# A change to a kernel

A Trainium2 kernel in raw Bass for eight cores. Each change is traced through the code before it is run; then its result is given, and at the end why.

## The inputs

From the reference program:

~~~python
kernel_name = 'mk_sandwich_d1_jaxref_1024_8476a2'
~~~

The reference program's inputs, by name, type and shape, before any split over the cores:

~~~text
L0_attn_x: float32 [2, 8192, 1024]
L0_attn_wq: float32 [1024, 1024]
L0_attn_wk: float32 [1024, 1024]
L0_attn_wv: float32 [1024, 1024]
L0_attn_wg: float32 [1024, 1024]
L0_attn_wo: float32 [1024, 1024]
L0_ffn_gate_w: float32 [16, 1024]
L0_ffn_gate_b: float32 [16]
L0_ffn_We1: float32 [16, 1024, 512]
L0_ffn_be1: float32 [16, 512]
L0_ffn_We2: float32 [16, 512, 1024]
L0_ffn_be2: float32 [16, 1024]
L0_ffn_We3: float32 [16, 1024, 512]
L0_ffn_be3: float32 [16, 512]
L0_ffn_ws1: float32 [1024, 1024]
L0_ffn_bs1: float32 [1024]
L0_ffn_ws2: float32 [1024, 1024]
L0_ffn_bs2: float32 [1024]
L0_ffn_ws3: float32 [1024, 1024]
L0_ffn_bs3: float32 [1024]
~~~

## The kernel

This version passes the check below. Parts that the changes do not touch are left out, as marked.

~~~python
import numpy as np
import ml_dtypes
from contextlib import ExitStack
import concourse.bass as bass
import concourse.mybir as mybir
from concourse.bass_utils import run_bass_kernel_spmd
F32 = mybir.dt.float32
BF16 = mybir.dt.bfloat16
U32 = mybir.dt.uint32
I32 = mybir.dt.int32
AF = mybir.ActivationFunctionType
ALU = mybir.AluOpType
AX = mybir.AxisListType
NCORE = 8
B, S, D = 2, 8192, 1024
H, DH = 16, 64
TCORE = S * B // NCORE
NT = TCORE // 128
PRE = 3 * TCORE
NPT = PRE // 128
E, INTER = 16, 512
EPS = 1e-5
ROPE_BASE = 10000.0
SBUF_BASE = 16512
SBUF_END = 229376
WNAMES = ("wq", "wk", "wv", "wg", "wo")
XR = 6
OWN_CASTS, SHARED_CASTS = (0, 2, 4, 6, 8, 10), (1, 5, 9)
YR = 6
BIG = 1.0e30
NRT = TCORE * 2 // 256 + E - 1
NCOL = 2 * NRT
WROW = 12 * D
class Arena:
    def __init__(self, nc, base=SBUF_BASE):
        self.nc = nc
        self.off = base
        self.hi = base
    def alloc(self, name, shape, dtype, align=64):
        per_part = int(np.prod(shape[1:])) * mybir.dt.size(dtype)
        self.off = (self.off + align - 1) // align * align
        t = self.nc.alloc_sbuf_tensor_at(name, list(shape), dtype, offset=self.off)
        self.off += per_part
        self.hi = max(self.hi, self.off)
        assert self.off <= SBUF_END, f"SBUF overflow at {name}: {self.off}"
        return t
def build_nc():
    nc = bass.Bass("TRN2", target_bir_lowering=False)
    def din(name, shape, dt=F32):
        return nc.dram_tensor(name, list(shape), dt, kind="ExternalInput").ap()
    x_own = din("x_own", [TCORE, D])
    x_pre = din("x_pre", [PRE, D])
    w_in = {n: din(n, [128, 8, D]) for n in WNAMES}
    gate_w = din("gate_w", [128, 8, E])
    gate_b = din("gate_b", [128, E])
    wexp = din("wexp", [E * 128, 12, D])
    bexp = din("bexp", [E * 128, 8])
    be2 = din("be2", [E + 1, D])
    wshr = din("wshr", [128, 24, D])
    bs1, bs3 = din("bs1", [128, 8]), din("bs3", [128, 8])
    ident_in = din("ident_in", [128, 128], BF16)
    cos_own = din("cos_own", [128, NT, DH])
    sin_own = din("sin_own", [128, NT, DH])
    cos_pre_h = din("cos_pre", [128, NPT, DH], BF16)
    sin_pre_h = din("sin_pre", [128, NPT, DH], BF16)
    cmask_h = din("cmask", [128, 128], BF16)
    vdec_own_h = din("vdec_own", [128, NT, H])
    dec_own_h = din("dec_own", [128, NT, H])
    tri_h, one_h = din("tri", [128, 128], BF16), din("ones", [128, 128], BF16)
    iota_h, pcol_h = din("iota", [128, 128], BF16), din("pcol", [128, 1])
    order_h = din("order", [128, 2 * NT])
    below_h = din("below", [128, E, E])
    tileno_h, steps_h = din("tileno", [128, NRT]), din("steps", [128, 8])
    rev16_h = din("rev16", [128, E])
    rev4_h = din("rev4", [128, 4])
    vdec_h = din("vdec", [128, NPT, H])
    out_t = nc.dram_tensor("out", [TCORE, D], F32, kind="ExternalOutput").ap()
    x2d = nc.dram_tensor("x2d", [TCORE, D], BF16, kind="Internal").ap()
    wxbf = nc.dram_tensor("wxbf", [E * 128, WROW], BF16, kind="Internal").ap()
    wsbf = nc.dram_tensor("wsbf", [128, 24, D], BF16, kind="Internal").ap()
    ysc = nc.dram_tensor("ysc", [2 * TCORE, D], F32, kind="Internal").ap()
    xscr = nc.dram_tensor("xscr", [TCORE, D], F32, kind="Internal").ap()
    A = Arena(nc)
    ident = A.alloc("ident", [128, 128], BF16)
    tri_sb = A.alloc("tri_sb", [128, 128], BF16)
    one_sb = A.alloc("one_sb", [128, 128], BF16)
    iota_sb = A.alloc("iota_sb", [128, 128], BF16)
    pcol = A.alloc("pcol", [128, 1], F32)
    order_sb = A.alloc("order_sb", [128, 2 * NT], F32)
    below_sb = A.alloc("below_sb", [128, E, E], F32)
    tileno = A.alloc("tileno", [128, NRT], F32)
    steps = A.alloc("steps", [128, 8], F32)
    widx = A.alloc("widx", [128, NRT], U32)
    tokx = A.alloc("tokx", [128, NCOL], U32)
    ydst = A.alloc("ydst", [128, NCOL], U32)
    wgt = A.alloc("wgt", [128, 2, NT], F32)
    combine_fm = A.alloc("combine_fm", [E + 1, TCORE], BF16)
    gb_bcast = A.alloc("gb_bcast", [128, E], F32)
    bs1T = A.alloc("bs1T", [128, 8], F32)
    bs3T = A.alloc("bs3T", [128, 8], F32)
    be2_sb = A.alloc("be2_sb", [E + 1, D], BF16)
    gateT = A.alloc("gateT", [128, 8, E], BF16)
    bw = A.alloc("bw", [128, 3, 8], F32)
    Xln2_fm = A.alloc("Xln2_fm", [128, 8, TCORE], BF16)
    pre_top = A.off
    A.off = nc.lookup_mloc(Xln2_fm).addr
    cos_pre_sb = A.alloc("cos_pre_sb", [128, NPT, DH], BF16)
    sin_pre_sb = A.alloc("sin_pre_sb", [128, NPT, DH], BF16)
    vdec_sb = A.alloc("vdec_sb", [128, NPT, H], F32)
    k_pre = A.alloc("k_pre", [128, 2, D], BF16)
    v_pre = A.alloc("v_pre", [128, 2, D], BF16)
    assert A.off <= pre_top
    A.off = pre_top
    rev16 = A.alloc("rev16", [128, E], F32)
    rev4 = A.alloc("rev4", [128, 4], F32)
    mhalf = A.alloc("mhalf", [128, 1], F32)
# ... lines 117 to 151 left out
    def at(tile):
        return nc.lookup_mloc(tile).addr
    A.off = route_base
    GT = {n: A.alloc(f"gt_{n}", [128, NT, E], F32) for n in ("p", "s", "a", "b", "c", "d")}
    GS = {n: A.alloc(f"gs_{n}", [128, NT, 4], F32) for n in ("m1", "m2", "gs", "k", "w")}
    GC = {n: A.alloc(f"gc_{n}", [128, NT, 1], F32) for n in ("r", "m", "f")}
# ... lines 158 to 160 left out
    before = A.alloc("before", [128, 1 + NT, E], BF16)
# ... lines 162 to 180 left out
    assert A.off <= SBUF_END, A.off
    ws1 = nc.alloc_sbuf_tensor_at("ws1", [128, 8, D], BF16, offset=at(wT["wq"]))
    ws3 = nc.alloc_sbuf_tensor_at("ws3", [128, 8, D], BF16, offset=at(wT["wk"]))
    ws2 = nc.alloc_sbuf_tensor_at("ws2", [128, 8, D], BF16, offset=at(wT["wv"]))
    hs = nc.alloc_sbuf_tensor_at("hs", [128, 8, TCORE], BF16, offset=at(wT["wg"]))
    A.off = ffn_base
    wring = [A.alloc("wring0", [128, WROW], BF16), A.alloc("wring1", [128, WROW], BF16),
             nc.alloc_sbuf_tensor_at("wring2", [128, WROW], BF16, offset=at(ws1))]
    Xg = A.alloc("Xg", [128, 3, 2, D], BF16)
    XgT = A.alloc("XgT", [128, 2, 8, 256], BF16)
# ... lines 191 to 200 left out
    assert A.off <= at(hr)
    su_s = h1s.ap().rearrange("p a n -> p (a n)").rearrange("p (a n) -> p a n", n=512)
    pT = nc.alloc_psum_tensor("pT", [128, 8, 128], BF16)
    pA = nc.alloc_psum_tensor("pA", [128, 512], F32)
    pB = nc.alloc_psum_tensor("pB", [128, 512], F32)
    pQT = nc.alloc_psum_tensor("pQT", [128, 8, 128], BF16)
    pKT = nc.alloc_psum_tensor("pKT", [128, 8, 128], BF16)
    pS0 = nc.alloc_psum_tensor("pS0", [128, 512], F32)
    pS1 = nc.alloc_psum_tensor("pS1", [128, 512], F32)
    pO = nc.alloc_psum_tensor("pO", [128, 512], F32)
    pQT_f = pQT.ap().rearrange("p c n -> p (c n)").bitcast(F32)
    pKT_f = pKT.ap().rearrange("p c n -> p (c n)").bitcast(F32)
    UB = (pA[:, :], pB[:, :], pS0[:, :], pS1[:, :])
    SUP = ((pS0[:, :], pS1[:, :]), (pA[:, :], pB[:, :]))
    YBANK = (pO[:, :], pKT_f)
    PA, PS = (pA, pB), (pS0, pS1)
    pR = pQT_f
    ROT = ((pA[:, :], pB[:, :]), (pS0[:, :], pS1[:, :]), (pO[:, :], pKT_f))
    def bank_pair(t, k):
        return ROT[(7 * t + k) % 3]
# ... lines 221 to 225 left out
    out_tt = out_t.rearrange("(t p) d -> p t d", p=128)
    NX = NPT + NT
    PT = (pT, pQT)
    PR = (pO[:, :], pKT_f)
    tuse = {}
    for t in range(NT + 1):
        for what, tt in (("m", t - 1), ("x", t - 2), ("q", t), ("k", t), ("T", t + 1)):
            if 0 <= tt < NT:
                tuse[what, tt] = len(tuse) + 1
    tuse["x", NT - 1] = len(tuse) + 1
    with ExitStack() as ctx:
        def sem(name):
            return ctx.enter_context(nc.semaphore(name))
        s_ident, s_const, s_pre = sem("ld_ident"), sem("ld_const"), sem("ld_pretables")
        s_w = {n: sem(f"w_{n}") for n in WNAMES}
        s_gw, s_castb = sem("w_gate"), sem("cast_be2")
        s_x = tuple(sem(f"ld_x{i}") for i in range(XR))
        s_spill = tuple(sem(f"spill{i}") for i in range(XR))
        s_set, s_dv, s_pl = sem("dve_setup"), sem("dve_chain"), sem("pool_chain")
        s_bn, s_var, s_nmr, s_xln = sem("bn_done"), sem("ln_var"), sem("ln_nmr"), sem("xln_ready")
        s_xT, s_xfm = sem("xln_tr"), sem("xlnfm_ready")
        s_k0, s_kev0, s_kev1 = sem("k_half0"), sem("k_half0_read"), sem("k_half1_read")
        s_v0, s_vev0 = sem("v_half0"), sem("v_half0_read")
        s_pk, s_pv, s_rope, s_vev = sem("k_done"), sem("v_done"), sem("rope_done"), sem("v_ready")
        s_ps, s_rev = sem("pre_state"), sem("R_evicted")
        s_oq, s_ok, s_ov, s_og = sem("own_q"), sem("own_k"), sem("own_v"), sem("own_g")
        s_oqr, s_okr, s_ove, s_oge = sem("own_q_read"), sem("own_k_read"), sem("own_v_ready"), sem("own_g_read")
        s_qtm, s_ktm, s_gbf = sem("q_rotated"), sem("k_rotated"), sem("g_scaled")
        s_tb, s_tbe = sem("tbank_written"), sem("tbank_evicted")
        s_sc, s_msk, s_o, s_m = sem("scores"), sem("masked_ready"), sem("o_done"), sem("m_ready")
        s_st, s_rbd = sem("state_mm"), sem("R_bd_ready")
        s_wo, s_ap, s_u = sem("wo_done"), sem("ln2_applied"), sem("u_ready")
        s_bn2, s_var2, s_nmr2 = sem("ln2_bn"), sem("ln2_var"), sem("ln2_nmr")
        s_bn3, s_var3, s_nmr3, s_x2 = sem("ln3_bn"), sem("ln3_var"), sem("ln3_nmr"), sem("x2_tm")
        s_gl, s_gmx, s_gexp, s_comb = sem("gate_logits"), sem("gate_max"), sem("gate_exp"), sem("comb_ready")
        s_ct, s_cev = sem("comb_tr"), sem("combine_ready")
        s_xc, s_sc_ws, s_x2d = sem("expert_cast"), sem("shared_cast"), sem("x2_stored")
        s_ws = tuple(sem(f"ws{i}") for i in (1, 3, 2))
        s_su1, s_su3, s_sus, s_suev = sem("su_h1"), sem("su_h3"), sem("su_silu"), sem("su_ready")
        s_cho, s_rank, s_inv = sem("chosen_ready"), sem("rank_mm"), sem("invert_mm")
        s_hot, s_wix, s_tok = sem("hot_ready"), sem("widx_ready"), sem("tok_ready")
        s_wg = tuple(sem(f"wgather{i}") for i in range(3))
        s_xg = tuple(sem(f"xgather{i}") for i in range(3))
        s_xgT, s_xga, s_xgd = sem("xg_tr"), sem("xgT_half0"), sem("xgT_half1")
        s_u1, s_u3, s_sil, s_h = sem("up1"), sem("up3"), sem("silu_done"), sem("h_ready")
        s_y, s_ye0, s_ye1 = sem("y_mm"), sem("y_half0"), sem("y_half1")
        s_ysc = tuple(sem(f"y_scatter{i}") for i in range(4))
        s_z, s_zr, s_acc, s_yl = sem("z_mm"), sem("z_read"), sem("acc_ready"), tuple(sem(f"ld_y{i}") for i in range(YR))
        s_ul = tuple(sem(f"ld_u{i}") for i in range(8))
        s_bn4, s_var4, s_nmr4, s_ap4 = sem("ln4_bn"), sem("ln4_var"), sem("ln4_nmr"), sem("ln4_applied")
        s_out, s_ost = sem("out_ready"), tuple(sem(f"st_out{i}") for i in range(3))
        block = ctx.enter_context(nc.Block())
        @block.sync
        def _(sp):
            for i in range(3):
                sp.dma_start(out=xtile[:, i, :], in_=x_pre_t[:, i, :]).then_inc(s_x[i], 16)
            sp.dma_start(out=ident[:, :], in_=ident_in[:, :]).then_inc(s_ident, 16)
            sp.dma_start(out=cos_pre_sb[:, :, :], in_=cos_pre_h[:, :, :]).then_inc(s_pre, 16)
            sp.dma_start(out=sin_pre_sb[:, :, :], in_=sin_pre_h[:, :, :]).then_inc(s_pre, 16)
            sp.dma_start(out=vdec_sb[:, :, :], in_=vdec_h[:, :, :]).then_inc(s_pre, 16)
            for i in range(3, XR):
                sp.dma_start(out=xtile[:, i, :], in_=x_pre_t[:, i, :]).then_inc(s_x[i], 16)
            sp.dma_start(out=cos_own_sb[:, :, :], in_=cos_own[:, :, :]).then_inc(s_const, 16)
            sp.dma_start(out=sin_own_sb[:, :, :], in_=sin_own[:, :, :]).then_inc(s_const, 16)
            sp.dma_start(out=cmask_sb[:, :], in_=cmask_h[:, :]).then_inc(s_const, 16)
            sp.dma_start(out=vdo_sb[:, :, :], in_=vdec_own_h[:, :, :]).then_inc(s_const, 16)
            sp.dma_start(out=dco_sb[:, :, :], in_=dec_own_h[:, :, :]).then_inc(s_const, 16)
            sp.dma_start(out=gb_bcast[:, :], in_=gate_b[:, :]).then_inc(s_const, 16)
            sp.dma_start(out=tri_sb[:, :], in_=tri_h[:, :]).then_inc(s_const, 16)
            sp.dma_start(out=one_sb[:, :], in_=one_h[:, :]).then_inc(s_const, 16)
            sp.dma_start(out=iota_sb[:, :], in_=iota_h[:, :]).then_inc(s_const, 16)
            sp.dma_start(out=pcol[:, :], in_=pcol_h[:, :]).then_inc(s_const, 16)
            sp.dma_start(out=order_sb[:, :], in_=order_h[:, :]).then_inc(s_const, 16)
            sp.dma_start(out=below_sb[:, :, :], in_=below_h[:, :, :]).then_inc(s_const, 16)
            sp.dma_start(out=tileno[:, :], in_=tileno_h[:, :]).then_inc(s_const, 16)
            sp.dma_start(out=steps[:, :], in_=steps_h[:, :]).then_inc(s_const, 16)
            sp.dma_start(out=bs1T[:, :], in_=bs1[:, :]).then_inc(s_const, 16)
            sp.dma_start(out=bs3T[:, :], in_=bs3[:, :]).then_inc(s_const, 16)
            sp.dma_start(out=rev16[:, :], in_=rev16_h[:, :]).then_inc(s_const, 16)
            sp.dma_start(out=rev4[:, :], in_=rev4_h[:, :]).then_inc(s_const, 16)
            for i in range(XR, NPT + XR):
                sp.wait_ge(s_xln, i - XR + 1)
                src = x_pre_t[:, i, :] if i < NPT else x_own_t[:, i - NPT, :]
                sp.dma_start(out=xtile[:, i % XR, :], in_=src).then_inc(s_x[i % XR], 16)
            for t in range(NT):
                b = (NPT + t) % XR
                if t == NT - 2:
                    sp.wait_ge(s_sc_ws, 48)
                    sp.wait_ge(s_oq, 2 * NT)
                    sp.dma_start(out=ws1[:, :, :], in_=wsbf[:, 0:8, :]).then_inc(s_ws[0], 16)
                    sp.wait_ge(s_ok, 2 * NT)
                    sp.dma_start(out=ws3[:, :, :], in_=wsbf[:, 8:16, :]).then_inc(s_ws[1], 16)
                    sp.wait_ge(s_ov, 2 * NT)
                    sp.dma_start(out=ws2[:, :, :], in_=wsbf[:, 16:24, :]).then_inc(s_ws[2], 16)
                sp.wait_ge(s_x2, t + 1)
                sp.dma_start(out=x2d_t[:, t, :], in_=x2_bf[:, :]).then_inc(s_x2d, 16)
                sp.dma_start(out=xscr_t[:, t, :], in_=xtile[:, b, :]).then_inc(s_spill[b], 16)
                if t + XR < NT:
                    sp.wait_ge(s_spill[b], 16 * (t // XR + 1))
                    sp.dma_start(out=xtile[:, b, :], in_=x_own_t[:, t + XR, :]).then_inc(s_x[b], 16)
            for t in range(NT - XR, NT):
                sp.wait_ge(s_spill[(NPT + t) % XR], 16 * (t // XR + 1))
            def u_load(t):
                if t >= 8:
                    sp.wait_ge(s_out, t - 7)
                sp.dma_start(out=uring[:, (t + 4) % 8, :], in_=xscr_t[:, t, :]).then_inc(s_ul[t % 8], 16)
            sp.wait_ge(s_su3, 32)
            for t in range(4):
                u_load(t)
            for r in range(4):
                sp.wait_ge(s_ysc[r], 16 * ((NCOL - r + 3) // 4))
            for t in range(NT):
                if t >= YR:
                    sp.wait_ge(s_acc, t - YR + 1)
                sp.dma_start(out=ya[:, t % YR, :], in_=ysc_t[:, 0, t, :]).then_inc(s_yl[t % YR], 16)
                sp.dma_start(out=yb[:, t % YR, :], in_=ysc_t[:, 1, t, :]).then_inc(s_yl[t % YR], 16)
                if 2 <= t and t + 2 < NT:
                    u_load(t + 2)
            for k in range(3):
                sp.wait_ge(s_ost[k], 16 * len(range(k, NT, 3)))
        @block.gpsimd
        def _(pool):
            chain = [0]
            def wload(n):
                for c in range(2):
                    pool.dma_start(out=wT[n][:, 4 * c:4 * c + 4, :], in_=w_in[n][:, 4 * c:4 * c + 4, :]).then_inc(s_w[n], 16)
            def rsqrt(slot, done):
                pool.tensor_scalar(ve[:, slot, :], mv[:, slot, 1:2], EPS, None, ALU.add).then_inc(s_pl, 1)
                pool.wait_ge(s_pl, chain[0] + 1)
                pool.tensor_tensor(rstd[:, slot, :], ve[:, slot, :], mhalf[:, :], ALU.pow).then_inc(s_pl, 1)
                pool.wait_ge(s_pl, chain[0] + 2)
                chain[0] += 2
                pool.tensor_scalar(nmr[:, slot, :], mv[:, slot, 0:1], rstd[:, slot, :], -1.0, ALU.mult,
                                   ALU.mult).then_inc(done, 1)
            def ln1(i):
                pool.wait_ge(s_var, i + 1)
                if i >= 4:
                    pool.wait_ge(s_xln, i - 3)
                rsqrt(i % 4, s_nmr)
            wx3 = wxbf.rearrange("r (c d) -> r c d", d=D)
            def expert_cast(e):
                pool.dma_start(out=wx3[e * 128:(e + 1) * 128, :, :], in_=wexp[e * 128:(e + 1) * 128, :, :]).then_inc(s_xc, 16)
            wload("wk")
            wload("wv")
            pool.wait_ge(s_set, 3)
            for i in range(3):
                ln1(i)
            for n in ("wq", "wg", "wo"):
                wload(n)
            pool.dma_start(out=gateT[:, :, :], in_=gate_w[:, :, :]).then_inc(s_gw, 16)
            pool.dma_start(out=be2_sb[:, :], in_=be2[:, :]).then_inc(s_castb, 16)
            for i in range(3, NPT + 2):
                ln1(i)
                if i % 4 == 1 and i < 45:
                    expert_cast((i - 5) // 4)
            pool.wait_ge(s_const, 16 * 18)
            for t in range(NT + 1):
                if t + 2 < NT:
                    ln1(NPT + t + 2)
                if t > 0:
                    pool.wait_ge(s_var2, t)
                    if t > 2:
                        pool.wait_ge(s_ap, 2 * (t - 2))
                    rsqrt(4 + (t - 1) % 2, s_nmr2)
                    pool.wait_ge(s_var3, t)
                    if t > 2:
                        pool.wait_ge(s_x2, t - 2)
                    rsqrt(6 + (t - 1) % 2, s_nmr3)
                if t in OWN_CASTS:
                    expert_cast(10 + OWN_CASTS.index(t))
                elif t in SHARED_CASTS:
                    c = 8 * SHARED_CASTS.index(t)
                    pool.dma_start(out=wsbf[:, c:c + 8, :], in_=wshr[:, c:c + 8, :]).then_inc(s_sc_ws, 16)
                if t < NT:
                    pool.wait_ge(s_oge, 2 * t + 2)
                    if t > 0:
                        pool.wait_ge(s_m, 2 * t)
                    pool.tensor_tensor(g_bf.ap().rearrange("p (h d) -> p h d", d=DH),
                                       g_f.ap().rearrange("p (h d) -> p h d", d=DH),
                                       dco_sb[:, t, :][:, :, None].broadcast_to([128, H, DH]), ALU.mult).then_inc(s_gbf, 1)
            off = bass.IndirectOffsetOnAxis
            last_row, last_y = pool.to_reg(E * 128 - 1), pool.to_reg(2 * TCORE - 1)
            def weights(j):
                pool.indirect_dma_start(out=wring[j % 3][:, :], out_offset=None, in_=wxbf[:, :],
                                        in_offset=off(ap=widx[:, j:j + 1], axis=0),
                                        bounds_check=last_row, oob_is_err=False).then_inc(s_wg[j % 3], 16)
                pool.indirect_dma_start(out=bw[:, j % 3, :], out_offset=None, in_=bexp[:, :],
                                        in_offset=off(ap=widx[:, j:j + 1], axis=0),
                                        bounds_check=last_row, oob_is_err=False).then_inc(s_wg[j % 3], 16)
            def tokens(j):
                for a in range(2):
                    pool.indirect_dma_start(out=Xg[:, j % 3, a, :], out_offset=None, in_=x2d[:, :],
                                            in_offset=off(ap=tokx[:, 2 * j + a:2 * j + a + 1], axis=0)).then_inc(s_xg[j % 3], 16)
            pool.wait_ge(s_xc, 16 * E)
            pool.wait_ge(s_x2d, 16 * NT)
            for t in range(NT - XR, NT):
                pool.wait_ge(s_spill[(NPT + t) % XR], 16 * (t // XR + 1))
            pool.wait_ge(s_tok, 1)
            for j in range(2):
                weights(j)
                tokens(j)
            pool.wait_ge(s_su3, 32)
            weights(2)
            tokens(2)
            for j in range(NRT):
                if j + 3 < NRT:
                    pool.wait_ge(s_y, 4 * (j + 1))
                    pool.wait_ge(s_h, 4 * (j + 1))
                    pool.wait_ge(s_wg[j % 3], 32 * (j // 3 + 1))
# ... lines 435 to 437 left out
                for a in range(2):
# ... lines 439 to 441 left out
                    if n >= 4:
                        pool.wait_ge(s_ysc[n % 4], 16 * (n // 4))
                    pool.indirect_dma_start(out=ysc[:, :], out_offset=off(ap=ydst[:, n:n + 1], axis=0),
                                            in_=Yb[:, n % 4, :], in_offset=None,
                                            bounds_check=last_y, oob_is_err=False).then_inc(s_ysc[n % 4], 16)
# ... lines 447 to 452 left out
        def _(pe):
            pe.wait_ge(s_ident, 16)
            def tr8(src, bank):
                for ch in range(8):
                    last = pe.transpose(bank[:, ch, :], src[:, ch * 128:(ch + 1) * 128], ident[:, :])
                return last
            def half(wname, xf, bank, hf):
                for ch in range(8):
                    last = pe.matmul(bank, xf[:, ch * 128:(ch + 1) * 128],
                                     wT[wname][:, ch, hf * 512:(hf + 1) * 512], start=(ch == 0), stop=(ch == 7))
                return last
            def pre_T(i):
                pe.wait_ge(s_xln, i + 1)
                if i >= 2:
                    pe.wait_ge(s_xfm, i - 1)
                tr8(xln_bf[:, i % 2, :], PT[i % 2]).then_inc(s_xT, 1)
            def pre_S(i):
                pe.wait_ge(s_rope, i + 1)
                pe.wait_ge(s_vev, i + 1)
                for j in range(8):
                    last = pe.matmul(PR[j // 4][:, (j % 4) * 128:(j % 4 + 1) * 128],
                                     k_pre[:, i % 2, j * 128:(j + 1) * 128], v_pre[:, i % 2, j * 128:(j + 1) * 128],
                                     start=(i == 0 and j % 4 == 0), stop=(i == NPT - 1), skip_group_check=True)
                last.then_inc(s_ps, 1)
            pre_T(0)
# ... lines 478 to 502 left out
            def to_tbank(what, t, src, bank=pT):
                n = tuse[what, t]
                if n > 1:
                    pe.wait_ge(s_tbe, n - 1)
                else:
                    pe.wait_ge(s_xfm, NPT + 1)
                tr8(src, bank).then_inc(s_tb, 1)
            def wo_half(t, xf, hf):
                half("wo", xf, bank_pair(t + 1, 2)[hf], hf).then_inc(s_wo, 1)
            def attend(t):
                sb, ob = bank_pair(t, 5), bank_pair(t, 6)
                def scores(jj):
                    for j in range(4 * jj, 4 * jj + 4):
                        for r in range(2):
                            last = pe.matmul(sb[r][:, (j % 4) * 128:(j % 4 + 1) * 128], kT[r * 64:(r + 1) * 64, j, :],
                                             qT[r * 64:(r + 1) * 64, j, :], start=(j % 4 == 0), stop=True,
                                             skip_group_check=True)
                            if j % 4 == 3:
                                last.then_inc(s_sc, 1)
                def values(g4):
                    pe.wait_ge(s_msk, 4 * t + g4 + 1)
                    for jj in range(4):
                        h = 8 * (g4 // 2) + 2 * jj + g4 % 2
                        last = pe.matmul(ob[g4 // 2][:, (h % 8) * DH:(h % 8 + 1) * DH], masked[:, g4, jj * 128:(jj + 1) * 128],
                                         v_tm[:, h * DH:(h + 1) * DH], start=False, stop=True, skip_group_check=True)
                    last.then_inc(s_o, 1)
# ... lines 529 to 540 left out
                if t + 1 < NT:
                    for h in range(H):
                        j, r = h // 2, h % 2
                        last = pe.matmul(pR[r * 64:(r + 1) * 64, j * DH:(j + 1) * DH], k_tm[:, h * DH:(h + 1) * DH],
                                         v_tm[:, h * DH:(h + 1) * DH], start=(t == 0 and j == 0), stop=(t == NT - 2),
                                         skip_group_check=True)
                    last.then_inc(s_st, 1)
                values(2)
                values(3)
            for t in range(NT):
                xf = xlnfm[:, t % 2, :]
                pe.wait_ge(s_xfm, NPT + 1) if t == 0 else pe.wait_ge(s_tbe, tuse["T", t])
                for hf in range(2):
                    if t > 0:
                        pe.wait_ge(s_oge, 2 * t - 1 + hf)
                    else:
                        pe.wait_ge(s_kev0 if hf == 0 else s_kev1, NPT)
                    half("wq", xf, bank_pair(t, 0)[hf], hf).then_inc(s_oq, 1)
                if t > 0:
                    pe.wait_ge(s_m, 2 * t)
                    to_tbank("m", t - 1, m_tm)
                for hf in range(2):
                    if t > 0:
                        pe.wait_ge(s_msk, 4 * t - 1 + hf)
                    else:
                        pe.wait_ge(s_vev0 if hf == 0 else s_vev, NPT)
                    half("wk", xf, bank_pair(t, 1)[hf], hf).then_inc(s_ok, 1)
                if t > 1:
                    pe.wait_ge(s_x2, t - 1)
                    to_tbank("x", t - 2, x2_bf)
                if t > 0:
                    pe.wait_ge(s_tbe, tuse["m", t - 1])
                    wo_half(t - 1, mT.ap().rearrange("p c n -> p (c n)"), 0)
                    wo_half(t - 1, mT.ap().rearrange("p c n -> p (c n)"), 1)
                pe.wait_ge(s_qtm, t + 1)
                to_tbank("q", t, q_tm)
                for hf in range(2):
                    pe.wait_ge(s_oqr, 2 * t + 1 + hf)
                    half("wv", xf, bank_pair(t, 3)[hf], hf).then_inc(s_ov, 1)
                pe.wait_ge(s_ktm, t + 1)
                to_tbank("k", t, k_tm)
                for hf in range(2):
                    pe.wait_ge(s_okr, 2 * t + 1 + hf)
                    half("wg", xf, bank_pair(t, 4)[hf], hf).then_inc(s_og, 1)
                if t + 1 < NT:
                    pe.wait_ge(s_xln, NPT + t + 2)
                    to_tbank("T", t + 1, xln_bf[:, (t + 1) % 2, :])
                if t == 0:
                    pe.wait_ge(s_rev, 4)
                attend(t)
            pe.wait_ge(s_m, 2 * NT)
            to_tbank("m", NT - 1, m_tm)
            pe.wait_ge(s_x2, NT - 1)
            to_tbank("x", NT - 2, x2_bf)
            pe.wait_ge(s_tbe, tuse["m", NT - 1])
            wo_half(NT - 1, mT.ap().rearrange("p c n -> p (c n)"), 0)
            wo_half(NT - 1, mT.ap().rearrange("p c n -> p (c n)"), 1)
            def logits(t):
                for ch in range(8):
                    last = pe.matmul(pKT_f[:, t * E:(t + 1) * E], Xln2_fm[:, ch, t * 128:(t + 1) * 128], gateT[:, ch, :],
                                     start=(ch == 0), stop=(ch == 7))
                return last
            def shared_up(c):
                blk, o = divmod(c, 8)
                if c >= 2:
                    pe.wait_ge(s_suev, c - 1)
                for w, bank, done in ((ws1, SUP[c % 2][0], s_su1), (ws3, SUP[c % 2][1], s_su3)):
                    for ch in range(8):
                        last = pe.matmul(bank, w[:, ch, o * 128:(o + 1) * 128], Xln2_fm[:, ch, blk * 512:(blk + 1) * 512],
                                         start=(ch == 0), stop=(ch == 7))
                    last.then_inc(done, 1)
            pe.wait_ge(s_ws[0], 16)
            pe.wait_ge(s_ws[1], 16)
            pe.wait_ge(s_tbe, tuse["x", NT - 2])
            shared_up(0)
            pe.wait_ge(s_ap, 2 * NT)
            shared_up(1)
            pe.wait_ge(s_gw, 16)
            for t in range(NT - 1):
                logits(t)
            pe.wait_ge(s_x2, NT)
            to_tbank("x", NT - 1, x2_bf)
            shared_up(2)
            pe.wait_ge(s_tbe, tuse["x", NT - 1])
            logits(NT - 1).then_inc(s_gl, 1)
            for c in range(3, 10):
                shared_up(c)
            pe.wait_ge(s_cho, 1)
            flat = "p t e -> p (t e)"
            pe.matmul(pO[:, 0:NT * E], tri_sb[:, :], chosen.ap().rearrange(flat), start=True, stop=False)
            pe.matmul(pO[:, 0:NT * E], one_sb[:, :], before[:, 0:NT, :].rearrange(flat), start=False, stop=True)
            pe.matmul(pO[:, NT * E:NT * E + E], one_sb[:, :], before[:, NT, :], start=True, stop=True).then_inc(s_rank, 1)
            pe.wait_ge(s_comb, 1)
            for k, bank in enumerate((pT, pQT)):
                for tt in range(8):
                    last = pe.transpose(bank[0:E + 1, tt, :], comb_t[:, 8 * k + tt, :], ident[:, :])
                last.then_inc(s_ct, 1)
            for c in range(10, 18):
                shared_up(c)
            pe.wait_ge(s_hot, 1)
            for q in range(2 * NT):
                last = pe.matmul(pKT_f[:, 0:2 * NCOL], rowhot[:, q, :], colval[:, q, :, :].rearrange("p v n -> p (v n)"),
                                 start=(q == 0), stop=(q == 2 * NT - 1))
            last.then_inc(s_inv, 1)
            for c in range(18, 32):
                shared_up(c)
            def tokens_T(j):
                pe.wait_ge(s_xg[j % 3], 32 * (j // 3 + 1))
                if j > 0:
                    pe.wait_ge(s_xga, j)
                    pe.wait_ge(s_xgd, j)
                for a, bank in enumerate((pT, pQT)):
                    tr8(Xg[:, j % 3, a, :], bank).then_inc(s_xgT, 1)
            pe.wait_ge(s_cev, 2)
            tokens_T(0)
            for j in range(NRT):
                w = wring[j % 3]
                pe.wait_ge(s_wg[j % 3], 32 * (j // 3 + 1))
                pe.wait_ge(s_xga, j + 1)
                pe.wait_ge(s_xgd, j + 1)
                for p2 in range(2):
                    if j > 0:
                        pe.wait_ge(s_h, 4 * j - 2 + 2 * p2)
                    else:
                        pe.wait_ge(s_suev, 32)
                    for v, done in ((0, s_u1), (1, s_u3)):
                        for ii in range(2):
                            for ch in range(8):
                                c0 = v * 4 * D + ch * INTER + (2 * p2 + ii) * 128
                                last = pe.matmul(UB[2 * p2 + v][:, ii * 256:(ii + 1) * 256], w[:, c0:c0 + 128],
                                                 XgT[:, j % 2, ch, :], start=(ch == 0), stop=(ch == 7))
                        last.then_inc(done, 1)
                if j + 1 < NRT:
                    tokens_T(j + 1)
                pe.wait_ge(s_h, 4 * (j + 1))
                for a in range(2):
                    for dh in range(2):
                        if 2 * j + a > 0:
                            pe.wait_ge(s_ye0 if dh == 0 else s_ye1, 2 * j + a)
                        else:
                            pe.wait_ge(s_tok, 1)
                        for ich in range(4):
                            c0 = 8 * D + ich * D + dh * 512
                            last = pe.matmul(YBANK[dh], hr[:, j % 2, ich, a * 128:(a + 1) * 128], w[:, c0:c0 + 512],
                                             start=(ich == 0), stop=(ich == 3))
                        last.then_inc(s_y, 1)
            pe.wait_ge(s_ws[2], 16)
            pe.wait_ge(s_castb, 16)
            for t in range(NT):
                for hf in range(2):
                    n = 2 * t + hf
                    if n >= 4:
                        pe.wait_ge(s_zr, n - 3)
                    bank = UB[n % 4]
                    for ch in range(8):
                        pe.matmul(bank, hs[:, ch, t * 128:(t + 1) * 128], ws2[:, ch, hf * 512:(hf + 1) * 512],
                                  start=(ch == 0), stop=False)
                    pe.matmul(bank, combine_fm[:, t * 128:(t + 1) * 128], be2_sb[:, hf * 512:(hf + 1) * 512],
                              start=False, stop=True).then_inc(s_z, 1)
        @block.scalar
        def _(act):
            act.wait_ge(s_set, 3)
            def ln1(i):
                act.wait_ge(s_nmr, i + 1)
                if i >= 2:
                    act.wait_ge(s_xT, i - 1) if i <= NPT + 2 else act.wait_ge(s_tb, tuse["T", i - 2 - NPT])
                act.activation(xln_bf[:, i % 2, :], xtile[:, i % XR, :], AF.Identity,
                               bias=nmr[:, i % 4, :], scale=rstd[:, i % 4, :]).then_inc(s_xln, 1)
            def pre_xfm(i):
                act.wait_ge(s_xT, i + 1)
                if i >= 2:
                    act.wait_ge(s_pv, i - 1)
                act.activation(xlnfm[:, i % 2, :].rearrange("p (c n) -> p c n", n=128), PT[i % 2][:, :, :],
                               AF.Identity).then_inc(s_xfm, 1)
            ln1(0)
            ln1(1)
            pre_xfm(0)
            for i in range(NPT):
                pre_xfm(i + 1)
                ln1(i + 2)
            def shared_silu(c):
                act.wait_ge(s_su1, c + 1)
                if c >= 2:
                    act.wait_ge(s_suev, c - 1)
                act.activation(su_s[:, c % 2, :], SUP[c % 2][0], AF.Silu, bias=bs1T[:, c % 8:c % 8 + 1]).then_inc(s_sus, 1)
            def from_tbank(what, t, dst):
                act.wait_ge(s_tb, tuse[what, t])
                act.activation(dst, pT[:, :, :], AF.Identity).then_inc(s_tbe, 1)
            for t in range(NT + 1):
                if t > 0:
                    if t > 1:
                        act.wait_ge(s_wo, 2 * (t - 1))
                    from_tbank("m", t - 1, mT[:, :, :])
                if 0 < t and t + 1 < NT:
                    ln1(NPT + t + 1)
                if t > 1:
# ... lines 737 to 760 left out
                if t > 0:
                    act.wait_ge(s_nmr3, t)
                    if t > 1:
                        act.wait_ge(s_tb, tuse["x", t - 2])
                        act.wait_ge(s_x2d, 16 * (t - 1))
                    act.activation(x2_bf[:, :], xtile[:, (NPT + t - 1) % XR, :], AF.Identity,
                                   bias=nmr[:, 6 + (t - 1) % 2, :], scale=rstd[:, 6 + (t - 1) % 2, :]).then_inc(s_x2, 1)
# ... lines 768 to 773 left out
            def tokens_T(j):
                act.wait_ge(s_xgT, 2 * j + 1)
                if j >= 2:
                    act.wait_ge(s_u3, 2 * (j - 1))
                act.activation(XgT[:, j % 2, :, 0:128], pT[:, :, :], AF.Identity).then_inc(s_xga, 1)
# ... lines 779 to 806 left out
        def _(dve):
            chain = [0]
            def link(inst):
                inst.then_inc(s_dv, 1)
                chain[0] += 1
            def settle():
                dve.wait_ge(s_dv, chain[0])
# ... lines 814 to 817 left out
            def moments(halves, slot, count, s_bnx, s_varx):
                dve.bn_stats(bnb[:, slot, 0:6], halves[0])
                dve.bn_stats(bnb[:, slot, 6:12], halves[1]).then_inc(s_bnx, 1)
                dve.wait_ge(s_bnx, count)
                dve.bn_aggr(mv[:, slot, :], bnb[:, slot, :]).then_inc(s_varx, 1)
            def ln1(i):
                dve.wait_ge(s_x[i % XR], 16 * (i // XR + 1))
                if i >= 4:
                    dve.wait_ge(s_nmr, i - 3)
                moments((xtile[:, i % XR, 0:512], xtile[:, i % XR, 512:1024]), i % 4, i + 1, s_bn, s_var)
            rA = ropeA.ap().rearrange("p (h s d) -> p h s d", s=2, d=32)
            rB = ropeB.ap().rearrange("p (h s d) -> p h s d", s=2, d=32)
            def turn(k, bank, cos_sb, sin_sb, i):
                c8 = cos_sb[:, i, :].rearrange("p (s d) -> p s d", s=2)[:, None, :, :].broadcast_to([128, 8, 2, 32])
                s8 = sin_sb[:, i, :].rearrange("p (s d) -> p s d", s=2)[:, None, :, :].broadcast_to([128, 8, 2, 32])
                pv = bank.rearrange("p (h s d) -> p h s d", s=2, d=32)
                dve.tensor_tensor(rA[:, 8 * k:8 * k + 8, :, :], pv, c8, ALU.mult)
                return dve.tensor_tensor(rB[:, 8 * k:8 * k + 8, :, :], pv[:, :, ::-1, :], s8, ALU.mult)
            def scaled_v(k, dst, bank, dec):
                return dve.tensor_tensor(dst[:, k * 512:(k + 1) * 512].rearrange("p (h d) -> p h d", d=DH),
                                         bank.rearrange("p (h d) -> p h d", d=DH),
                                         dec[:, 8 * k:8 * k + 8][:, :, None].broadcast_to([128, 8, DH]), ALU.mult)
            def pre_rope(i):
                for k, (done, freed) in enumerate(((s_k0, s_kev0), (s_pk, s_kev1))):
                    dve.wait_ge(done, i + 1)
                    if k == 0 and i > 0:
                        dve.wait_ge(s_rope, i)
                    turn(k, PA[k][:, :], cos_pre_sb, sin_pre_sb, i).then_inc(freed, 1)
                dve.wait_ge(s_kev1, i + 1)
                dve.tensor_add(k_pre[:, i % 2, :], ropeA[:, :], ropeB[:, :]).then_inc(s_rope, 1)
            def pre_v(i):
                for k, (done, freed) in enumerate(((s_v0, s_vev0), (s_pv, s_vev))):
                    dve.wait_ge(done, i + 1)
                    scaled_v(k, v_pre[:, i % 2, :], PS[k][:, :], vdec_sb[:, i, :]).then_inc(freed, 1)
# ... lines 852 to 870 left out
            def own_rope(t, pair, done, freed, dst, ready, before):
                for k in range(2):
                    dve.wait_ge(done, 2 * t + 1 + k)
                    if k == 0 and before is not None:
                        dve.wait_ge(before[0], before[1])
                    turn(k, pair[k], cos_own_sb, sin_own_sb, t).then_inc(freed, 1)
                dve.wait_ge(freed, 2 * t + 2)
                dve.tensor_add(dst[:, :], ropeA[:, :], ropeB[:, :]).then_inc(ready, 1)
            cm4 = cmask_sb[:, :][:, None, :].broadcast_to([128, 4, 128])
            for t in range(NT + 1):
                if t < NT:
                    if t > 0:
                        dve.wait_ge(s_tb, tuse["q", t - 1])
                    own_rope(t, bank_pair(t, 0), s_oq, s_oqr, q_tm, s_qtm, (s_ktm, t) if t > 0 else (s_rope, NPT))
                    if t + 2 < NT:
                        ln1(NPT + t + 2)
                    if t > 0:
                        dve.wait_ge(s_st, t)
                        dve.wait_ge(s_tb, tuse["k", t - 1])
                    own_rope(t, bank_pair(t, 1), s_ok, s_okr, k_tm, s_ktm, (s_qtm, t + 1))
                if t > 0:
                    wo = bank_pair(t, 2)
# ... lines 893 to 896 left out
                if t < NT:
                    if t > 0:
                        dve.wait_ge(s_o, 4 * t)
                    for k in range(2):
                        dve.wait_ge(s_ov, 2 * t + 1 + k)
                        scaled_v(k, v_tm[:, :], bank_pair(t, 3)[k], vdo_sb[:, t, :]).then_inc(s_ove, 1)
                if t > 0:
# ... lines 904 to 913 left out
                def mask(g4):
                    dve.wait_ge(s_sc, 4 * t + g4 + 1)
                    dve.tensor_tensor(masked[:, g4, :].rearrange("p (h n) -> p h n", n=128),
                                      sb[g4 % 2].rearrange("p (h n) -> p h n", n=128), cm4, ALU.mult).then_inc(s_msk, 1)
# ... lines 918 to 926 left out
                for k in range(2):
                    dve.wait_ge(s_o, 4 * t + 2 * k + 2)
                    if k == 0 and t > 0:
                        dve.wait_ge(s_tb, tuse["m", t - 1])
                    dve.tensor_tensor(m_tm[:, k * 512:(k + 1) * 512], ob[k], g_bf[:, k * 512:(k + 1) * 512],
                                      ALU.mult).then_inc(s_m, 1)
            def shared_h(c):
                blk, o = divmod(c, 8)
                dve.wait_ge(s_sus, c + 1)
                dve.wait_ge(s_su3, c + 1)
                dve.scalar_tensor_tensor(hs[:, o, blk * 512:(blk + 1) * 512], SUP[c % 2][1], bs3T[:, o:o + 1],
                                         su_s[:, c % 2, :], ALU.add, ALU.mult).then_inc(s_suev, 1)
# ... lines 939 to 941 left out
            def v4(tile):
                return tile.ap().rearrange("p t (g e) -> p t g e", g=4)
            def col(tile, n):
                return tile[:, :, :].broadcast_to([128, NT, n])
            def col4(tile):
                return tile.ap()[:, :, :, None].broadcast_to([128, NT, 4, 4])
            def step(inst):
                link(inst)
                settle()
            def first_max(src, n, rev, eq, one):
                step(dve.tensor_reduce(TM[:, :, 0], src, AX.X, ALU.max))
                step(dve.tensor_tensor(eq, src, col(TM, n), ALU.is_equal))
                step(dve.tensor_tensor(eq, eq, rev, ALU.mult))
                step(dve.tensor_reduce(TF[:, :, 0], eq, AX.X, ALU.max))
                step(dve.tensor_tensor(one, col(TF, n), rev, ALU.is_equal))
# ... lines 957 to 1032 left out
            step(dve.tensor_scalar(col_i[:, :, :], slot_i[:, :, :], 7, None, ALU.arith_shift_right))
            dve.tensor_copy(row_f[:, :], row_i.ap().rearrange("p k t -> p (k t)"))
            step(dve.tensor_copy(col_f[:, :], col_i.ap().rearrange("p k t -> p (k t)")))
            dve.tensor_tensor(colhot[:, :, :], iota_sb[:, 0:NCOL][:, None, :].broadcast_to([128, 2 * NT, NCOL]),
                              col_f[:, :, None].broadcast_to([128, 2 * NT, NCOL]), ALU.is_equal)
# ... lines 1038 to 1065 left out
            def tokens_T(j):
                dve.wait_ge(s_xgT, 2 * j + 2)
                if j >= 2:
                    dve.wait_ge(s_u3, 2 * (j - 1))
                dve.tensor_copy(XgT[:, j % 2, :, 128:256], pQT[:, :, :]).then_inc(s_xgd, 1)
            tokens_T(0)
            for j in range(NRT):
                for ich in range(4):
                    n = 4 * j + ich
                    dve.wait_ge(s_sil, n + 1)
                    dve.wait_ge(s_u3, 2 * j + ich // 2 + 1)
                    if ich == 0 and j >= 2:
                        dve.wait_ge(s_y, 4 * (j - 1))
                    dve.scalar_tensor_tensor(hr[:, j % 2, ich, :], UB[2 * (ich // 2) + 1][:, (ich % 2) * 256:(ich % 2 + 1) * 256], bw[:, j % 3, 4 + ich:5 + ich],
# ... lines 1080 to 1111 left out
def _tables(core):
# ... lines 1113 to 1116 left out
    def rope_tabs(positions):
        th = positions[:, :, None] * inv[None, None, :]
        cos = np.cos(th)
        cos = np.concatenate([cos, cos], axis=2)
        sin = np.sin(th)
        sin_signed = np.concatenate([-sin, sin], axis=2)
        return cos.astype(np.float32), sin_signed.astype(np.float32)
# ... lines 1124 to 1137 left out
    order = np.arange(2 * NT, dtype=np.float32) - 64.0
    below = (np.arange(E)[None, :] < np.arange(E)[:, None]).astype(np.float32)
    def rows(a, dt=np.float32):
        return np.ascontiguousarray(np.broadcast_to(np.asarray(a, dtype=dt)[None], (128,) + np.shape(a)))
    return dict(cos_own=cos_o, sin_own=sin_o, cos_pre=cos_p, sin_pre=sin_p,
# ... lines 1143 to 1146 left out
                rev16=np.tile(np.arange(E, 0, -1, dtype=np.float32), (128, 1)),
                rev4=np.tile(np.arange(4, 0, -1, dtype=np.float32), (128, 1)), vdec=np.ascontiguousarray(vdec),
                ident_in=np.eye(128, dtype=ml_dtypes.bfloat16))
def _by_input(w):
    w = np.asarray(w)
    return np.ascontiguousarray(w.T.reshape(8, 128, w.shape[0]).transpose(1, 0, 2))
def _rows8(w):
    return np.asarray(w).reshape(8, 128, D).transpose(1, 0, 2)
def _bias_rows(b):
    return np.asarray(b).reshape(E, 4, 128).transpose(0, 2, 1).reshape(E * 128, 4)
def _expert_rows(w1, w3, w2):
    def by_row(w, n):
        return np.asarray(w).reshape(E, n, 128, -1).transpose(0, 2, 1, 3).reshape(E * 128, 4 * D)
    return np.ascontiguousarray(np.concatenate([by_row(w1, 8), by_row(w3, 8), by_row(w2, 4)], axis=1)).reshape(E * 128, 12, D)
_NC_CACHE = {}
def kernel(L0_attn_x, L0_attn_wq, L0_attn_wk, L0_attn_wv, L0_attn_wg, L0_attn_wo,
# ... lines 1163 to 1165 left out
    X = np.ascontiguousarray(np.asarray(L0_attn_x, dtype=np.float32))
    shared = dict(
# ... lines 1168 to 1172 left out
        be2=np.ascontiguousarray(np.concatenate([np.asarray(L0_ffn_be2), np.asarray(L0_ffn_bs2).reshape(1, D)])),
        wshr=np.ascontiguousarray(np.concatenate([_rows8(L0_ffn_ws1), _rows8(L0_ffn_ws3), _rows8(L0_ffn_ws2)], axis=1)),
        bs1=np.ascontiguousarray(np.asarray(L0_ffn_bs1).reshape(8, 128).T),
        bs3=np.ascontiguousarray(np.asarray(L0_ffn_bs3).reshape(8, 128).T),
# ... lines 1177 to 1199 left out
~~~

## The check

Each version is built for the chip and then run in the instruction-level simulator with its race detector on. The run must end, and the outputs must be finite and agree with the reference within bounds. A version can fail by a data race, a semaphore race, a deadlock, NaN or inf, wrong values, a read of memory that it has not written, or a refusal by the build. The simulator fills memory that was never written with NaN and refuses most reads of bytes that still belong to an earlier tile.

## Change 1, to the kernel above

~~~diff
--- before.py
+++ after.py
@@ -25,7 +25,6 @@
 SBUF_END = 229376
 WNAMES = ("wq", "wk", "wv", "wg", "wo")
 XR = 6
-OWN_CASTS, SHARED_CASTS = (0, 2, 4, 6, 8, 10), (1, 5, 9)
 YR = 6
 BIG = 1.0e30
 NRT = TCORE * 2 // 256 + E - 1
@@ -77,7 +76,6 @@
     out_t = nc.dram_tensor("out", [TCORE, D], F32, kind="ExternalOutput").ap()
     x2d = nc.dram_tensor("x2d", [TCORE, D], BF16, kind="Internal").ap()
     wxbf = nc.dram_tensor("wxbf", [E * 128, WROW], BF16, kind="Internal").ap()
-    wsbf = nc.dram_tensor("wsbf", [128, 24, D], BF16, kind="Internal").ap()
     ysc = nc.dram_tensor("ysc", [2 * TCORE, D], F32, kind="Internal").ap()
     xscr = nc.dram_tensor("xscr", [TCORE, D], F32, kind="Internal").ap()
     A = Arena(nc)
@@ -259,8 +257,8 @@
         s_bn3, s_var3, s_nmr3, s_x2 = sem("ln3_bn"), sem("ln3_var"), sem("ln3_nmr"), sem("x2_tm")
         s_gl, s_gmx, s_gexp, s_comb = sem("gate_logits"), sem("gate_max"), sem("gate_exp"), sem("comb_ready")
         s_ct, s_cev = sem("comb_tr"), sem("combine_ready")
-        s_xc, s_sc_ws, s_x2d = sem("expert_cast"), sem("shared_cast"), sem("x2_stored")
-        s_ws = tuple(sem(f"ws{i}") for i in (1, 3, 2))
+        s_xc, s_x2d = sem("expert_cast"), sem("x2_stored")
+        s_ws13, s_ws2 = tuple(sem(f"ws13_{i}") for i in range(4)), sem("ws2")
         s_su1, s_su3, s_sus, s_suev = sem("su_h1"), sem("su_h3"), sem("su_silu"), sem("su_ready")
         s_cho, s_rank, s_inv = sem("chosen_ready"), sem("rank_mm"), sem("invert_mm")
         s_hot, s_wix, s_tok = sem("hot_ready"), sem("widx_ready"), sem("tok_ready")
@@ -309,14 +307,6 @@
                 sp.dma_start(out=xtile[:, i % XR, :], in_=src).then_inc(s_x[i % XR], 16)
             for t in range(NT):
                 b = (NPT + t) % XR
-                if t == NT - 2:
-                    sp.wait_ge(s_sc_ws, 48)
-                    sp.wait_ge(s_oq, 2 * NT)
-                    sp.dma_start(out=ws1[:, :, :], in_=wsbf[:, 0:8, :]).then_inc(s_ws[0], 16)
-                    sp.wait_ge(s_ok, 2 * NT)
-                    sp.dma_start(out=ws3[:, :, :], in_=wsbf[:, 8:16, :]).then_inc(s_ws[1], 16)
-                    sp.wait_ge(s_ov, 2 * NT)
-                    sp.dma_start(out=ws2[:, :, :], in_=wsbf[:, 16:24, :]).then_inc(s_ws[2], 16)
                 sp.wait_ge(s_x2, t + 1)
                 sp.dma_start(out=x2d_t[:, t, :], in_=x2_bf[:, :]).then_inc(s_x2d, 16)
                 sp.dma_start(out=xscr_t[:, t, :], in_=xtile[:, b, :]).then_inc(s_spill[b], 16)
@@ -376,8 +366,8 @@
             pool.dma_start(out=be2_sb[:, :], in_=be2[:, :]).then_inc(s_castb, 16)
             for i in range(3, NPT + 2):
                 ln1(i)
-                if i % 4 == 1 and i < 45:
-                    expert_cast((i - 5) // 4)
+                if i % 5 == 3 and i > 3:
+                    expert_cast((i - 8) // 5)
             pool.wait_ge(s_const, 16 * 18)
             for t in range(NT + 1):
                 if t + 2 < NT:
@@ -391,11 +381,18 @@
                     if t > 2:
                         pool.wait_ge(s_x2, t - 2)
                     rsqrt(6 + (t - 1) % 2, s_nmr3)
-                if t in OWN_CASTS:
-                    expert_cast(10 + OWN_CASTS.index(t))
-                elif t in SHARED_CASTS:
-                    c = 8 * SHARED_CASTS.index(t)
-                    pool.dma_start(out=wsbf[:, c:c + 8, :], in_=wshr[:, c:c + 8, :]).then_inc(s_sc_ws, 16)
+                if t < NT and t % 2 == 0:
+                    expert_cast(8 + t // 2)
+                if t == NT - 1:
+                    pool.wait_ge(s_oq, 2 * NT)
+                    pool.wait_ge(s_ok, 2 * NT)
+                    for c in range(4):
+                        cs = slice(c * 256, (c + 1) * 256)
+                        pool.dma_start(out=ws1[:, :, cs], in_=wshr[:, 0:8, cs]).then_inc(s_ws13[c], 16)
+                        pool.dma_start(out=ws3[:, :, cs], in_=wshr[:, 8:16, cs]).then_inc(s_ws13[c], 16)
+                if t == NT:
+                    pool.wait_ge(s_ov, 2 * NT)
+                    pool.dma_start(out=ws2[:, :, :], in_=wshr[:, 16:24, :]).then_inc(s_ws2, 16)
                 if t < NT:
                     pool.wait_ge(s_oge, 2 * t + 2)
                     if t > 0:
@@ -602,6 +599,8 @@
                 return last
             def shared_up(c):
                 blk, o = divmod(c, 8)
+                if c < 8 and c % 2 == 0:
+                    pe.wait_ge(s_ws13[c // 2], 32)
                 if c >= 2:
                     pe.wait_ge(s_suev, c - 1)
                 for w, bank, done in ((ws1, SUP[c % 2][0], s_su1), (ws3, SUP[c % 2][1], s_su3)):
@@ -609,8 +608,6 @@
                         last = pe.matmul(bank, w[:, ch, o * 128:(o + 1) * 128], Xln2_fm[:, ch, blk * 512:(blk + 1) * 512],
                                          start=(ch == 0), stop=(ch == 7))
                     last.then_inc(done, 1)
-            pe.wait_ge(s_ws[0], 16)
-            pe.wait_ge(s_ws[1], 16)
             pe.wait_ge(s_tbe, tuse["x", NT - 2])
             shared_up(0)
             pe.wait_ge(s_ap, 2 * NT)
@@ -684,7 +681,7 @@
                             last = pe.matmul(YBANK[dh], hr[:, j % 2, ich, a * 128:(a + 1) * 128], w[:, c0:c0 + 512],
                                              start=(ich == 0), stop=(ich == 3))
                         last.then_inc(s_y, 1)
-            pe.wait_ge(s_ws[2], 16)
+            pe.wait_ge(s_ws2, 16)
             pe.wait_ge(s_castb, 16)
             for t in range(NT):
                 for hf in range(2):
~~~

### Trace

1. The hunks in order.
   - `OWN_CASTS, SHARED_CASTS` and the DRAM tensor `wsbf` are deleted.
   - `s_sc_ws` and the three `s_ws` become `s_ws13[0..3]` and `s_ws2`.
   - SP loses its block at `t == NT - 2`: four waits and three loads.
   - The prefix-loop cast condition on gpsimd becomes `i % 5 == 3 and i > 3`, with index `(i - 8) // 5`.
   - The own-loop casts become `expert_cast(8 + t // 2)` on even t. Direct casting loads of ws1 and ws3 in column chunks are added at t = NT-1, and of ws2 at t = NT.
   - `shared_up` waits `s_ws13[c // 2]` for 32, the two `s_ws` waits on PE go, and the z phase waits `s_ws2`.

2. Constants. TCORE = 8192*2//8 = 2048, so NT = 16. PRE = 6144, so NPT = 48. E = 16. One expert is rows `e * 128:(e + 1) * 128` of `wxbf`.

3. Leftover names: do deleted names still have readers? In the printed lines the uses of `wsbf`, `s_sc_ws`, `s_ws` and the two tuples were the removed ones, and every one of them is edited. The net semaphore growth is one, from a total near 140, against the 256 on the core, of which some are reserved. Closed.

4. SP's removed block. Its waits on `s_oq`, `s_ok` and `s_ov` protected the overwriting of wq, wk and wv by ws1, ws3 and ws2, which alias them. The new loads carry the same waits on gpsimd: `pool.wait_ge(s_oq, 2 * NT)` and `pool.wait_ge(s_ok, 2 * NT)` before ws1/ws3, and `pool.wait_ge(s_ov, 2 * NT)` before ws2. Value 32 is the last of two increments per t over 16 trips, attached to the matmuls. SP's later `u_load` still follows `s_su3` at 32. The overwrite stays ordered behind the old readers.

5. Can the new waits stall gpsimd against PE? At t = 15, `s_oq` 32 needs PE's wq halves of trip 15. Those need `s_oge` 29 and 30 (trip 14's g reads) and the T transpose of tile 15. The `ln1(NPT + 15)` behind that transpose is issued by gpsimd at t = 13. `s_ok` 32 needs `s_m` 30, whose g_bf for trip 14 was made at t = 14, and `s_msk` 59 and 60 from trip 14. None needs g_bf of trip 15, which gpsimd makes after these waits. At t = 16, `s_ov` 32 needs the trip-15 rotated q and `s_oqr` from DVE, with no later gpsimd work involved. No cycle appears in the printed lines.

6. The chunks. `cs` is 256 columns, so chunk c holds output blocks o = 2c and 2c+1. `shared_up(0)` reads columns 0:128 and `shared_up(1)` reads 128:256, both from chunk 0. c = 2 waits chunk 1, and c = 6 waits chunk 3 and covers c = 7. From c = 8 all four were already waited on by the same in-order engine. Each `s_ws13[c]` gets two DMAs of 16, and 32 is the full count. The source `wshr` is F32 and the destination is BF16. The Trainium skill's DMA page says a casting DMA must come from GpSimd, and these do. Shapes [128, 8, 256] agree on both sides. Wring2, at ws1's place, is filled only after `s_su3` 32, hence after all chunks landed.

7. ws2: one DMA of 16 on `s_ws2`, source blocks 16:24, waited on by PE before the z matmuls. It is complete and under its own name.

8. The expert casts, by hand. The loop is `for i in range(3, NPT + 2)`, so i runs 3 to 49. `i % 5 == 3 and i > 3` holds for 8, 13, 18, 23, 28, 33, 38, 43 and 48. The indices `(i - 8) // 5` are 0, 1, 2, 3, 4, 5, 6, 7 and 8. That is nine casts, because 48 is below 50.
   The own loop gives `8 + t // 2` for t = 0, 2, ..., 14: 8, 9, ..., 15. That is eight casts.
   Expert 8 is therefore cast twice, and the total is 17. The old code gave i = 5, 9, ..., 41 (ten casts, 0..9) plus 10..15, exactly 16. The old bound `i < 45` has no counterpart in the new condition.

9. Does anything order the two casts of expert 8? Both write `wx3[1024:1152, :, :]` from gpsimd. Between them stand `ln1(49)`, `wait_ge(s_const, 288)` and `ln1(50)`, whose waits concern `s_var`, `s_xln` and `s_pl`. No wait names `s_xc`; its only printed wait is the later `pool.wait_ge(s_xc, 16 * E)`. The Trainium skill's DMA page says that two DMAs through the same queue are not ordered in their writes, and that the completion semaphore is the ordering available. So these are two unordered writes to the same DRAM bytes. They carry equal values, so the numbers would not differ, but the accesses conflict on every schedule.

10. What follows from the count? `pool.wait_ge(s_xc, 16 * E)` asks for 256, while 17 DMAs deliver 272. The value 256 can be reached while parts of one cast are still missing, the last one (expert 15) being the likely one. The gathers `weights(0)` and `weights(1)` read `wxbf` behind this wait, and this wait no longer proves every cast. This wait can thus be met by differing sets of increments, which is also a semaphore fault, but it comes later in the run than step 9.

11. Coverage: indices 0..15 are all cast at least once, so no row is left unwritten, and the second copy does not change values.

12. Weighing. The shared-weight rework closes everywhere traced. The cast schedule does not: the repeated expert 8 is an unordered write after write at the t = 0 cast, certain from the loop bounds. The overcounted `s_xc` is a second fault, met at the wait on it, and could be reported as a semaphore race. The forecast is a failure, with a data race on `wxbf` first.

Verdict before the run: it fails with a data race (chance of passing: 6 in 100).

### Result

The version failed with a data race.

~~~text
RaceCondition: Single-core race (core 0)
WRITE(wxbf) without proper synchronization with prior op WRITE(wxbf) that updates expert_cast to 144, but this WRITE only waited on expert_cast >= 0. Both are SDMA packets (numbered per (queue, engine) ring, over the whole run, in the order their producers registered them): prior is packets on SWDGE queue 0 (qPoolDynamic) engines 0,1,2,3,4,5,6,7,8,9,10,11,12,13,14,15 (#20 on engine 0); current is packets on SWDGE queue 0 (qPoolDynamic) engines 0,1,2,3,4,5,6,7,8,9,10,11,12,13,14,15 (#21 on engine 0): same ring (engine 0), but no packet from #20 up to (not including) #21 carries DMB or WB, and a [cut]
Prior Instruction I-798 :  PL DMACopy out=[dt.bfloat16@wxbf_set+12582912:[[16384, 96], [1, 16384]]] in=[dt.float32@wexp_set+12582912:[[16384, 96], [1, 16384]]] queue=qPoolDynamic mode=Copy oob_is_err=True cce_op=AluOpType.bypass single_packet=False ant_dge_precooked=False  update:S[expert_cast]+=16
Current Instruction I-814 :  PL DMACopy out=[dt.bfloat16@wxbf_set+12582912:[[16384, 96], [1, 16384]]] in=[dt.float32@wexp_set+12582912:[[16384, 96], [1, 16384]]] queue=qPoolDynamic mode=Copy oob_is_err=True cce_op=AluOpType.bypass single_packet=False ant_dge_precooked=False  update:S[expert_cast]+=16
~~~

## Trying a fix

Steps 8 and 9 found this. `expert_cast` 144 is the ninth cast, I-798, at i = 48. I-814 is the cast at t = 0. Both start at element 12582912 = 1024 * 12288, expert 8. The prefix condition needs an upper bound that stops it after expert 7.

~~~diff
--- before.py
+++ after.py
@@ -367,5 +367,5 @@
             for i in range(3, NPT + 2):
                 ln1(i)
-                if i % 5 == 3 and i > 3:
+                if i % 5 == 3 and 3 < i < 48:
                     expert_cast((i - 8) // 5)
             pool.wait_ge(s_const, 16 * 18)
~~~

The prefix now casts experts 0 to 7 at i = 8, 13, ..., 43, and the own loop casts 8 to 15. Each row block is written once, and 16 casts give exactly the 256 that the wait on `s_xc` asks for, so the fault of step 10 goes too. The patch adds no wait. What remains is a fault in the direct shared-weight loads that the race hid; steps 4 to 7 hold on a second reading. Chance of passing: 91 in 100.

The patched version passed the check.

The run confirms that nothing else in the change fails the check; the patched version was not run on a chip. The patch cures the fault: only the repeated cast at i = 48 goes, no order is added, and no part of the change is given up. Expert 8 is cast at t = 0. Skipping the t = 0 cast while keeping i = 48 would also leave each expert cast once.

## Why change 1 failed

The rule comes from the message and from the Trainium skill's DMA page: one ring does not order two DMAs' writes; a completion wait does. The kernel before the change needed no such wait between casts, because it cast 0 to 9 (bound `i < 45`) and then 10 to 15, each once.

On a chip the reported pair writes identical bytes from the same source, so it alone would not alter values. The extra 16 also lets `pool.wait_ge(s_xc, 16 * E)` pass at 256 of 272, before some cast has landed. Whether a gather would then read stale rows is not run.

The trace in hindsight. The forecast was right, and by the real cause. Steps 8 and 9 decided it, and they hold.

The second fault, in step 10, is absent from the patched version: 16 casts make exactly the 256 that the wait asks for. Its naming of expert 15 as the likely late cast remains a guess, not run. Step 5's absence of a cycle rests partly on left-out DVE and ScalarE lines; the patched version, which keeps those gpsimd waits, settles it for the simulator.

To carry over. When a change moves work between two loops that share an index range, list every index that each loop issues, check that each occurs once or that a wait on the first write's completion stands before the second, and compare the total number of increments with the wait that collects them.
